# A change to a kernel

A Trainium2 kernel in raw Bass. Each change is traced through the code before it is run; then its result is given, and at the end why.

## The inputs

The reference program's inputs, by name, type and shape:

~~~text
x: float32 [1354, 256]
adj: float32 [1354, 1354]
L0_gnn_Wq: float32 [256, 256]
L0_gnn_bq: float32 [256]
L0_gnn_Wk: float32 [256, 256]
L0_gnn_bk: float32 [256]
L0_gnn_Wv: float32 [256, 256]
L0_gnn_bv: float32 [256]
L1_gnn_W_sa: float32 [256, 256]
L1_gnn_a_sa: float32 [1, 512]
L1_gnn_W_gcnb: float32 [256, 256]
L1_gnn_b_gcnb: float32 [256]
L1_gnn_Wa: float32 [1, 512]
L1_gnn_ba: float32 [1]
L1_gnn_Wb: float32 [1, 512]
L1_gnn_bb: float32 [1]
L2_gnn_W: float32 [256, 256]
L2_gnn_b: float32 [256]
L3_gnn_W: float32 [256, 256]
L3_gnn_U: float32 [256, 256]
~~~

## The kernel

This version passes the check below. Parts that the changes do not touch are left out, as marked.

~~~python
from contextlib import ExitStack
import concourse.bass as bass
from concourse import mybir
ALU = mybir.AluOpType
ACT = mybir.ActivationFunctionType
F32 = mybir.dt.float32
F32R = mybir.dt.float32r
AX_X = mybir.AxisListType.X
P = 128
N = 1354
D = 256
C = D // P
NB = -(-N // P)
NP = NB * P
LAST = N - (NB - 1) * P
W = D + 2
WA = D + 4
BANK = 512
SCORE_CHUNKS = [(0, 452), (452, 452), (904, N - 904)]
PAIRS = (NB + 1) // 2
XB = 3
PER_BANK = 4
P_CHUNKS = [(b * BANK, min((b + 1) * BANK, N)) for b in range(XB)]
# ... lines 24 to 29 stand in the diff
    with ExitStack() as ctx:
        def sb(name, shape, dt=F32):
            return ctx.enter_context(nc.sbuf_tensor(name, shape, dt))
        def ps(name, shape):
            return ctx.enter_context(nc.psum_tensor(name, shape, F32))
        def sem(name):
            return ctx.enter_context(nc.semaphore(name))
        def f(ap):
            return ap.bitcast(F32)
        def tiles(ap):
            return ap.rearrange("p (t m) -> p t m", m=P)
        x_sb = sb("x_sb", [P, NB, D])
        adjT_sb = sb("adjT_sb", [P, NB, NB * P])
        hT_hi = sb("hT_hi", [P, NB * W], F32R)
        hT_lo = sb("hT_lo", [P, NB * W], F32R)
        v_hi = sb("v_hi", [P, NB, W], F32R)
        v_lo = sb("v_lo", [P, NB, W], F32R)
        wa_hi = sb("wa_hi", [P, C, WA], F32R)
        wa_lo = sb("wa_lo", [P, C, WA], F32R)
        wb_hi = sb("wb_hi", [P, C, W], F32R)
        wb_lo = sb("wb_lo", [P, C, W], F32R)
        wl_hi = sb("wl_hi", [P, C, P], F32R)
        wl_lo = sb("wl_lo", [P, C, P], F32R)
        wv_sb = sb("wv_sb", [P, C, W])
# ... lines 54 to 59 stand in the diff
        cols_sb = sb("cols_sb", [P, 6, C])
        wlr = sb("wlr", [P, C, 2])
        bqk = sb("bqk", [P, C])
        bqc = sb("bqc", [P, 1])
        bq_rep = sb("bq_rep", [P, C, P])
        ident = sb("ident", [P, P])
        a_buf = [sb(f"a_buf{u}", [P, NP]) for u in range(2)]
        m_buf = [sb(f"m_buf{u}", [P, NP], F32R) for u in range(2)]
        s_buf = sb("s_buf", [P, NP])
        p_buf = sb("p_buf", [P, NP])
# ... lines 70 to 77 left out
        vb_buf = sb("vb_buf", [P, 2, D])
        stats = sb("stats", [P, 6])
# ... lines 80 to 83 left out
        mr_all = sb("mr_all", [P, NB, 2])
        right_all = sb("right_all", [P, NB])
        ext_all = sb("ext_all", [P, NB, 2])
        ones = sb("ones", [P, 1])
        r_all = sb("r_all", [P, NB])
# ... lines 89 to 104 left out
        g = [t[:, :].rearrange("p (b w) -> p b w", w=W) for t in (hT_hi, hT_lo)]
        slb = a_buf[0]
        s_pair = [s_buf, a_buf[1]]
        def h_block(i, layer):
# ... lines 109 to 121 stand in the diff
        ps_x = ps("ps_x", [P, XB, BANK])
        ps_o = ps("ps_o", [P, BANK])
        ps_t = ps("ps_t", [P, BANK])
        ps_pair = [ps_o, ps_t]
        ps_xa = [ps_o[:, :], ps_s[:, 0, :]]
        ps_xb = [ps_t[:, :], ps_s[:, 1, :]]
        ps_left = [ps_s[:, 2, :], ps_x[:, 2, :]]
        x_in = [sem(f"x_in{part}") for part in range(len(X_PARTS))]
        w_in, v_in, lw_in, adjT_in = (sem(n) for n in ("w_in", "v_in", "lw_in", "adjT_in"))
        w2_in, w3_in = sem("w2_in"), sem("w3_in")
        adj_in = [sem("adj_in0"), sem("adj_in1")]
        out_sent = sem("out_sent")
# ... lines 134 to 139 stand in the diff
        proj_done, biased = sem("proj_done"), sem("biased")
        vhi_done, vlo_done = sem("vhi_done"), sem("vlo_done")
        t_done, thi_done, tlo_done = sem("t_done"), sem("thi_done"), sem("tlo_done")
        scored, added, maxed, shifted, nb_done = (sem("scored"), sem("added"), sem("maxed"), sem("shifted"),
                                                  sem("nb_done"))
        exp_done, p_done, p_end_done, pt_done = sem("exp_done"), sem("p_done"), sem("p_end_done"), sem("pt_done")
        phi_done, plo_done, agg_done = sem("phi_done"), sem("plo_done"), sem("agg_done")
        hi_used, hi1_used, ahi_used = sem("hi_used"), sem("hi1_used"), sem("ahi_used")
        rinv_done, x_added = sem("rinv_done"), sem("x_added")
        rstd_set = sem("rstd_set")
        bv_added, half_added, summed = sem("bv_added"), sem("half_added"), sem("summed")
        eye_added, mask3_done = sem("eye_added"), sem("mask3_done")
        sums_done, masked_done, leaky_done, exp1_done = (sem("sums_done"), sem("masked_done"), sem("leaky_done"),
                                                         sem("exp1_done"))
        nonzero_done, deg_mm = sem("nonzero_done"), sem("deg_mm")
# ... lines 155 to 167 left out
        def wait(eng, s, value):
            if not (isinstance(value, int) and value <= 0):
                eng.wait_ge(s, value + 1 if any(s is t for t in from_one) else value)
# ... lines 171 to 180 left out
        def products(eng, out_ap, lhs, rhs, first, last, skip=False):
            eng.matmul(out_ap, lhs[0], rhs[0], start=first, stop=False, skip_group_check=skip)
            eng.matmul(out_ap, lhs[0], rhs[1], start=False, stop=False, skip_group_check=skip)
            return eng.matmul(out_ap, lhs[1], rhs[0], start=False, stop=last, skip_group_check=skip)
# ... lines 185 to 202 stand in the diff
                    if not isinstance(i, int) or i >= 2:
                        wait_apart(sp, added, 3 * i - 3)
                        wait_apart(sp, nonzero_done, i - 1)
                elif not isinstance(i, int) or i >= 2:
                    wait(sp, p_done, (XB - 1) * (i - 1))
                    wait_apart(sp, p_end_done, i - 1)
                sp.dma_start(a_buf[u][:, 0:N], adj[bass.ds(i * P, P), :]).then_inc(adj_in[u], 16)
            def adj_last(a):
                if a == 0:
                    wait(sp, added, 3 * (NB - 2))
                    wait(sp, nonzero_done, NB - 2)
                else:
                    wait(sp, p_done, (XB - 1) * (NB - 2))
                    wait(sp, p_end_done, NB - 2)
# ... lines 217 to 230 stand in the diff
            sp.wait_ge(w_lo_set, 5)
            sp.dma_start(w3_sb, w3.rearrange("(c p) n -> p c n", p=P)).then_inc(w3_in, 16)
            sp.wait_ge(exp1_done, NB)
            adj_rows(0, 0, 0, 1)
            adj_rows(1, 1, 0, 1)
            with sp.Fori(1, (NB - 1) // 2, 1) as k:
# ... lines 237 to 239 left out
            def send(i):
                wait(sp, x_added, NB + i + 1)
                sp.dma_start(out[bass.ds(i * P, P), :], x_sb[:, i, :]).then_inc(out_sent, 16)
            with sp.Fori(0, NB - 1, 1) as i:
                send(i)
            wait(sp, x_added, 2 * NB)
# ... lines 246 to 248 left out
        def _(pool):
# ... lines 250 to 263 left out
            for part, (b0, b1) in enumerate(X_PARTS):
                b1 = NB if part == len(X_PARTS) - 1 else b1
                wait(pool, mv_done, b1)
                pool.tensor_scalar(mr_all[:, b0:b1, 1], mr_all[:, b0:b1, 1], EPS, None, ALU.add)
                pool.tensor_scalar(mr_all[:, b0:b1, 0], mr_all[:, b0:b1, 0], -1.0, None,
                                   ALU.mult).then_inc(veps_set, 1)
                pool.wait_ge(veps_set, part + 1)
                pool.tensor_tensor(mr_all[:, b0:b1, 1], mr_all[:, b0:b1, 1], mhalf[:, 0:1].broadcast_to((P, b1 - b0)),
                                   ALU.pow).then_inc(rstd_set, 1)
                pool.wait_ge(rstd_set, part + 1)
                pool.tensor_tensor(mr_all[:, b0:b1, 0], mr_all[:, b0:b1, 0], mr_all[:, b0:b1, 1],
                                   ALU.mult).then_inc(ln_done, b1 - b0)
            def count(i, rows):
                wait(pool, counted, i + 1)
                wait(pool, nonzero_done, i + 1)
                pool.tensor_tensor(cnt[0:rows, 0:N], f(cnt[0:rows, 0:N]), f(m_tmp[0:rows, 0:N]),
                                   ALU.add).then_inc(counted, 1)
# ... lines 281 to 286 stand in the diff
                count(i + 1, P)
                ln(i, NB)
# ... lines 289 to 293 left out
            pool.tensor_scalar(x_sb[:, :, :], x_sb[:, :, :], 0.5, None, ALU.add).then_inc(half_added, 1)
# ... lines 295 to 337 left out
            def times_s(i, u):
                for b, (at, end) in enumerate(P_CHUNKS[:-1]):
                    wait(pool, exp_done, XB * (NB + i) + b + 1)
                    pool.tensor_tensor(p_buf[:, at:end], p_buf[:, at:end], a_buf[u][:, at:end],
                                       ALU.mult).then_inc(p_done, 1)
# ... lines 343 to 350 left out
            pool.tensor_tensor(a_buf[0][:, (NB - 1) * P:N], a_buf[0][:, (NB - 1) * P:N], ident[:, 0:LAST],
                               ALU.add).then_inc(eye_added, 1)
            times_s(NB - 2, 1)
            times_s(NB - 1, 0)
# ... lines 355 to 361 stand in the diff
                if layer in (1, 2) and i >= 3:
                    wait(act, proj_done, layer * NB + i - 2)
                act.activation(h_block(i, layer)[0], ps_x[:, i % 2, 0:D].rearrange("p (c n) -> p c n", c=C),
                               ACT.Relu).then_inc(hhi_done, 1)
            def z(i, layer):
# ... lines 367 to 369 left out
                act.activation(z_buf[:, i % 2, :], x_sb[:, i, :], ACT.Identity, bias=mr_all[:, i, 0:1],
                               scale=mr_all[:, i, 1:2]).then_inc(z_done, 1)
            def project_ahead(layer):
# ... lines 373 to 379 stand in the diff
                else:
                    wait(act, proj_done, layer * NB + i + 1)
# ... lines 382 to 394 stand in the diff
                        values(i - 1, layer)
                    if i + 4 < NB:
                        z(i + 4, layer)
            def t_hi_part(pair, n, a):
                wait(act, t_done, a * PAIRS + pair + 1)
                for c in range(C):
                    src = ps_t[:, c * D:c * D + n]
                    if a == 0:
                        ins = act.activation(t_hi[:, c, 0:n], src, ACT.Identity, bias=bqk[:, c:c + 1])
                    else:
                        ins = act.activation(t_hi[:, c, 0:n], src, ACT.Copy)
                ins.then_inc(thi_done, 1)
            def exp(i, u, a):
                wait(act, nb_done, a * NB + i + 1)
                wait(act, pt_done, XB * (a * NB + i))
                for b, (at, end) in enumerate(P_CHUNKS):
                    act.activation(p_buf[:, at:end], s_buf[:, at:end], ACT.Exp, bias=nb[:, 0:1],
                                   scale=1.0 if a else 2.0, accum_out=rowsum3[:, u, b:b + 1]).then_inc(exp_done, 1)
            def p_hi_part(i, a):
                for b in range(XB):
                    n = min(PER_BANK, NB - PER_BANK * b) * P
                    wait(act, pt_done, XB * (a * NB + i) + b + 1)
                    if b == 0:
# ... lines 418 to 426 stand in the diff
                    exp(i + 1, 1, a)
                    t_hi_part(k + 1, 2 * P, a)
                    p_hi_part(i + 1, a)
                    exp(i + 2, 0, a)
                p_hi_part(NB - 3, a)
                exp(NB - 2, 1, a)
                t_hi_part(PAIRS - 1, P, a)
                p_hi_part(NB - 2, a)
                exp(NB - 1, 0, a)
# ... lines 436 to 455 stand in the diff
                act.activation(at_hi[:, :], adjT_sb[:, i, :], ACT.Copy).then_inc(ahi_done, 1)
            act.wait_ge(adjT_in, 16)
            adj_hi(0)
            project_all(1)
            def exp1(i, u):
# ... lines 461 to 463 left out
                act.activation(pt_hi[:, :], s_pair[u][:, :], ACT.Exp, scale=-1.0 / TINY).then_inc(phi1_done, 1)
                act.activation(p_buf[:, :], s_pair[u][:, :], ACT.Exp, scale=-1.0 / TINY).then_inc(exp1_done, 1)
# ... lines 466 to 492 left out
                step1(2 * k + 1, 1)
                step1(2 * k + 2, 0)
# ... lines 495 to 511 stand in the diff
            def split_w(dst, src, hi, n):
                dve.wait_ge(w_hi_set, n)
                dve.tensor_tensor(dst, src, f(hi), ALU.subtract).then_inc(w_lo_set, 1)
            def ln_stats(i, base):
                wait_apart(dve, mv_done, base + i)
                dve.bn_stats(stats[:, :], x_sb[:, i, :]).then_inc(stats_done, 1)
                wait(dve, ln_done, base + i)
                wait_apart(dve, stats_done, base + i + 1)
                dve.bn_aggr(mv[:, :], stats[:, :]).then_inc(mv_done, 1)
            def h_lo_part(i, layer):
                wait(dve, hhi_done, layer * NB + i + 1)
                hi, lo = h_block(i, layer)
                dve.scalar_tensor_tensor(out=lo, in0=ps_x[:, i % 2, 0:D].rearrange("p (c n) -> p c n", c=C),
                                         scalar=0.0, in1=f(hi), op0=ALU.max, op1=ALU.subtract).then_inc(hlo_done, 1)
            def bias(i):
# ... lines 527 to 558 stand in the diff
                        v_lo_part(i - 1, layer)
                    if i + 2 < NB:
                        h_lo_part(i + 2, layer)
            def t_lo_part(pair, n, a):
                wait(dve, thi_done, a * PAIRS + pair + 1)
                for c in range(C):
                    src = ps_t[:, c * D:c * D + n]
                    if a == 0:
                        ins = dve.scalar_tensor_tensor(out=t_lo[:, c, 0:n], in0=src, scalar=bqk[:, c:c + 1],
                                                       in1=f(t_hi[:, c, 0:n]), op0=ALU.add, op1=ALU.subtract)
                    else:
                        ins = dve.tensor_tensor(t_lo[:, c, 0:n], src, f(t_hi[:, c, 0:n]), ALU.subtract)
                ins.then_inc(tlo_done, 1)
# ... lines 572 to 616 left out
            def add_out(i, u, a):
                wait(dve, exp_done, XB * (a * NB + i) + XB)
                wait(dve, rinv_done, a * NB + i)
                dve.tensor_reduce(rowsum[:, :], rowsum3[:, u, :], AX_X, ALU.add).then_inc(summed, 1)
# ... lines 621 to 625 left out
                dve.scalar_tensor_tensor(out=x_sb[:, i, :], in0=ps_o[:, 0:D], scalar=rinv[:, 0:1], in1=x_sb[:, i, :],
                                         op0=ALU.mult, op1=ALU.add).then_inc(x_added, 1)
# ... lines 628 to 639 stand in the diff
                    i = 2 * k
                    p_lo_part(i, a)
                    add_adj(i + 1, 1, k, a)
                    mask_rows(i + 2, 0, k + 1, a)
                    t_lo_part(k + 1, 2 * P, a)
                    times_s(i + 1, 1, a)
                    add_out(i, 0, a)
                    p_lo_part(i + 1, a)
                    add_adj(i + 2, 0, k + 1, a)
                    mask_rows(i + 3, 1, k + 1, a)
                    times_s(i + 2, 0, a)
                    add_out(i + 1, 1, a)
                p_lo_part(NB - 3, a)
                add_adj(NB - 2, 1, (NB - 2) // 2, a)
                mask_rows(NB - 1, 0, (NB - 1) // 2, a)
                t_lo_part(PAIRS - 1, P, a)
                times_s(NB - 2, 1, a)
                add_out(NB - 3, 0, a)
                p_lo_part(NB - 2, a)
                add_adj(NB - 1, 0, (NB - 1) // 2, a)
                times_s(NB - 1, 0, a)
                add_out(NB - 2, 1, a)
                p_lo_part(NB - 1, a)
                if before_last:
                    before_last()
                add_out(NB - 1, 0, a)
            dve.memset(f(v_hi[:, :, D:D + 1]), 1.0)
            dve.memset(f(v_hi[:, :, D + 1:W]), 0.0)
            dve.memset(f(v_lo[:, :, D:W]), 0.0)
# ... lines 669 to 675 stand in the diff
            dve.tensor_copy(wg_sb[:, :, D + 1:W], cols_sb[:, 4, :].unsqueeze(2))
            dve.tensor_copy(wsa_sb[:, :, D + 1:D + 2], cols_sb[:, 3, :].unsqueeze(2))
# ... lines 678 to 723 stand in the diff
                dve.scalar_tensor_tensor(out=s_pair[u][:, :], in0=adjT_sb[:, i, :], scalar=0.0, in1=s_pair[u][:, :],
                                         op0=ALU.is_equal, op1=ALU.add).then_inc(masked_done, 1)
            def leaky(i, u):
                wait(dve, masked_done, i + 1)
                dve.scalar_tensor_tensor(out=s_pair[u][:, :], in0=s_pair[u][:, :], scalar=0.01, in1=s_pair[u][:, :],
                                         op0=ALU.mult, op1=ALU.max).then_inc(leaky_done, 1)
            def p1_lo(i):
                wait(dve, exp1_done, i + 1)
                wait(dve, xa_done, i)
                dve.tensor_tensor(pt_lo[:, :], p_buf[:, :], f(pt_hi[:, :]), ALU.subtract).then_inc(plo1_done, 1)
            def gates_in(i, u):
# ... lines 735 to 737 left out
                dve.tensor_tensor(zz[:, :], ps_xb[u][:, D:W], ext_all[:, i, :], ALU.add).then_inc(zz_done, 1)
# ... lines 739 to 793 left out
            def mask2(i, u):
                if not isinstance(i, int) or i >= 2:
                    wait(dve, agg2_done, i - 1)
                dve.tensor_scalar(m_buf[u][:, :], adjT_sb[:, i, :], 0.0, None, ALU.not_equal).then_inc(mask2_done, 1)
            def out2(i, u):
                wait(dve, agg2_done, i + 1)
                dve.scalar_tensor_tensor(out=x_sb[:, i, :], in0=ps_pair[u][:, 0:D], scalar=rdeg[:, bass.ds(i, 1)],
                                         in1=x_sb[:, i, :], op0=ALU.mult, op1=ALU.add).then_inc(x2_added, 1)
# ... lines 802 to 808 left out
                    mask2(2 * k + u + 1, 1 - u)
                    out2(2 * k + u, u)
# ... lines 811 to 849 stand in the diff
                if i >= 2:
                    wait(pe, hlo_done, layer * NB + i - 1)
                u = i % 2
                for c in range(C):
# ... lines 854 to 864 stand in the diff
                    wa = wa_hi[:, c, :], wa_lo[:, c, :]
# ... lines 866 to 882 stand in the diff
                for i in range(NB):
# ... lines 884 to 889 stand in the diff
                    for c in range(C):
                        ins = products(pe, ps_t[:, m * D:m * D + n],
                                       (wa_hi[:, c, m * P:(m + 1) * P], wa_lo[:, c, m * P:(m + 1) * P]),
                                       (hT[0][:, c, bass.ds(at, n)], hT[1][:, c, bass.ds(at, n)]), c == 0, c == C - 1)
                ins.then_inc(t_done, 1)
            def score(i, u, pair, a):
                wait(pe, tlo_done, a * PAIRS + pair + 1)
                mine = slice(u * P, (u + 1) * P)
                for n, (at, size) in enumerate(SCORE_CHUNKS):
                    wait(pe, added, 3 * (a * NB + i - 1) + n + 1)
                    for c in range(C):
                        ins = products(pe, ps_s[:, n, 0:size], (t_hi[:, c, mine], t_lo[:, c, mine]),
                                       (hT[0][:, c, at:at + size], hT[1][:, c, at:at + size]), c == 0, c == C - 1)
                    ins.then_inc(scored, 1)
            def transpose_p(i, a):
                for b in range(XB):
# ... lines 906 to 913 left out
                    for t in range(n):
                        j = PER_BANK * b + t
                        ins = pe.transpose(ps_x[:, b, t * P:(t + 1) * P], p_buf[:, j * P:(j + 1) * P], ident[:, :])
                    ins.then_inc(pt_done, 1)
            def weighted(out_ap, p, v, wait_lo, hi_sem):
                for j in range(NB):
                    at = slice(j * P, (j + 1) * P)
                    pe.matmul(out_ap, p[0][:, at], v[0](j), start=(j == 0), stop=False)
                    ins = pe.matmul(out_ap, p[0][:, at], v[1](j), start=False, stop=False)
                ins.then_inc(hi_sem, 1)
                wait_lo()
                for j in range(NB):
                    ins = pe.matmul(out_ap, p[1][:, j * P:(j + 1) * P], v[0](j), start=False, stop=(j == NB - 1))
                return ins
            def aggregate(i, a):
                wait(pe, x_added, a * NB + i)
# ... lines 930 to 938 stand in the diff
                    i = 2 * k
                    score(i + 1, 1, k, a)
                    make_t(k + 1, 2 * P * (k + 1), 2 * P, a)
                    aggregate(i, a)
                    transpose_p(i + 1, a)
                    score(i + 2, 0, k + 1, a)
                    aggregate(i + 1, a)
                    transpose_p(i + 2, a)
                score(NB - 2, 1, PAIRS - 2, a)
                make_t(PAIRS - 1, (NB - 1) * P, P, a)
                aggregate(NB - 3, a)
                transpose_p(NB - 2, a)
                score(NB - 1, 0, PAIRS - 1, a)
# ... lines 952 to 959 stand in the diff
                wait(pe, ahi_done, i + 1)
                if later:
                    wait(pe, t2_done, i - 1)
                    wait(pe, zz_done, 2 * i - 2)
                weighted(ps_xb[u][:, 0:W], (at_hi, at_lo), (lambda j: g[0][:, j, :], lambda j: g[1][:, j, :]),
# ... lines 965 to 968 left out
                weighted(ps_xa[u][:, 0:W], (pt_hi, pt_lo), (lambda j: v_hi[:, j, :], lambda j: v_lo[:, j, :]),
                         lambda: wait(pe, plo1_done, i + 1), hi1_used).then_inc(xa_done, 1)
            wait(pe, vlo_done, 3 * NB)
            aggregate1(0, 0)
            pe.wait_ge(counted, NB + 1)
            for j in range(NB):
                w = min(P, N - j * P)
                ins = pe.matmul(ps_x[0:w, 2, j:j + 1], f(cnt[:, j * P:j * P + w]), ones[:, :], start=True, stop=True)
            ins.then_inc(deg_mm, 1)
# ... lines 978 to 983 left out
            project_all(2, 6)
            def aggregate2(i, u, k):
                wait(pe, mask2_done, i + 1)
                for j in range(NB):
                    for part in (v_hi, v_lo):
                        ins = pe.matmul(ps_pair[u][:, 0:D], m_buf[u][:, j * P:(j + 1) * P], part[:, j, 0:D],
                                        start=(j == 0 and part is v_hi), stop=(j == NB - 1 and part is v_lo))
# ... lines 991 to 997 stand in the diff
    import numpy as _np
    import concourse.bacc as _bacc
# ... lines 1000 to 1026 left out
~~~

## The check

Each version is built for the chip and then run in the instruction-level simulator with its race detector on. The run must end, and the outputs must be finite and agree with the reference within bounds. A version can fail by a data race, a semaphore race, a deadlock, NaN or inf, wrong values, a read of memory that it has not written, or a refusal by the build. The simulator fills memory that was never written with NaN and refuses most reads of bytes that still belong to an earlier tile. The race detector takes semaphore waits and drains, with what follows from them, as order. Queue order serves between TensorE's matmuls and transposes, except in the row-tile case below; on another engine it does not order a compute instruction's write after an earlier compute instruction's read, whatever the distance. It also counts as data races, when nothing orders them, two engines on one PSUM bank and 32-partition quadrant, reads included; two matmuls from different row tiles of one tiling mode into one bank and quadrant; and two Pool instructions in which different Q7 cores both read or both write the same 16 partitions, the cores being counted from each operand's start partition. A wait on an engine's compute instruction covers its earlier compute instructions. Most reads of SBUF or PSUM bytes last written under another tensor's name are refused, padding included.

## Change 1, to the kernel above

~~~diff
--- before.py
+++ after.py
@@ -24,6 +24,7 @@
 X_PARTS = [(0, 3), (3, 7), (7, NB - 1)]
 EPS = 1e-5
 BIG = 3.0e38
+T_STEP = NB - 2
 TINY = 2.0 ** -60
 HALF_SCALE = 0.5 * D ** -0.5
 def graph_layers_kernel(nc, x, adj, adjT, wq, wk, wvT, wsa, wgcn, w2, w3, w3T, u3T, asa, cols, rows, eye, out):
@@ -54,6 +55,7 @@
         wsa_sb = sb("wsa_sb", [P, C, WA])
         wg_sb = sb("wg_sb", [P, C, W])
         gram = sb("gram", [P, C, D])
+        x_stats = sb("x_stats", [P, NB, 6])
         wl_sb = sb("wl_sb", [P, C, P])
         asa_sb = sb("asa_sb", [P, 2, D])
         rows_sb = sb("rows_sb", [P, 3 * D + 2])
@@ -109,13 +111,16 @@
             if layer in (0, 3):
                 return [t[:, :, i * P:(i + 1) * P] for t in hT]
             return [t[:, i % 3, :, :] for t in (h_hi, h_lo)]
+        def v_bank(i, layer):
+            return ps_s[:, i % 2 if layer == 1 else i % 3, :]
         m_tmp, cnt = m_buf
         w2_sb, w3_sb = wv_sb[:, :, 0:D], wg_sb[:, :, 0:D]
         t_hi, t_lo = [h[:, 0:2, :, :].rearrange("p a c n -> p (a c n)").rearrange("p (c n) -> p c n", c=C)
                       for h in (h_hi, h_lo)]
         t1_buf = vb_buf[:, 0, :]
-        wq_sb, wk_sb = [p_buf[:, n * C * D:(n + 1) * C * D].rearrange("p (c n) -> p c n", c=C) for n in range(2)]
-        w3T_sb, u3T_sb = [s_buf[:, n * C * D:(n + 1) * C * D].rearrange("p (c n) -> p c n", c=C) for n in range(2)]
+        wq_sb, wk_sb, w3T_sb, u3T_sb, gq, uw = [
+            adjT_sb[:, n // 2, (n % 2) * C * D:(n % 2 + 1) * C * D].rearrange("p (c n) -> p c n", c=C)
+            for n in range(6)]
         bv_row, b2_row, bg_row, bab = rows_sb[:, 0:D], rows_sb[:, D:2 * D], rows_sb[:, 2 * D:3 * D], rows_sb[:, 3 * D:]
         bq_col, bk_col = cols_sb[:, 0, :], cols_sb[:, 1, :]
         ps_s = ps("ps_s", [P, 3, BANK])
@@ -134,6 +139,7 @@
         passed = sem("passed")
         consts_set, pads_set, ident_in = sem("consts_set"), sem("pads_set"), sem("ident_in")
         prep_mm, prep_cp, prep_v = sem("prep_mm"), sem("prep_cp"), sem("prep_v")
+        cols_in, wv_in, uw_set, gram_set = sem("cols_in"), sem("wv_in"), sem("uw_set"), sem("gram_set")
         w_hi_set, w_lo_set = sem("w_hi_set"), sem("w_lo_set")
         stats_done, mv_done, veps_set, ln_done = sem("stats_done"), sem("mv_done"), sem("veps_set"), sem("ln_done")
         z_done, zt_done, hhi_done, hlo_done = sem("z_done"), sem("zt_done"), sem("hhi_done"), sem("hlo_done")
@@ -185,18 +191,26 @@
         block = ctx.enter_context(nc.Block())
         @block.sync
         def _(sp):
-            for part, (b0, b1) in enumerate(X_PARTS):
+            def weight(dst, src, signal):
+                sp.dma_start(dst, src.rearrange("(c p) n -> p c n", p=P)).then_inc(signal, 16)
+            def x_part(part):
+                b0, b1 = X_PARTS[part]
                 sp.dma_start(x_sb[:, b0:b1, :],
                              x[b0 * P:b1 * P, :].rearrange("(b p) d -> p b d", p=P)).then_inc(x_in[part], 16)
+            sp.dma_start(cols_sb[:, :, :], cols).then_inc(cols_in, 16)
+            x_part(0)
+            weight(wq_sb[:, :, :], wq, w_in)
+            weight(wk_sb[:, :, :], wk, w_in)
+            x_part(1)
+            weight(wv_sb[:, :, 0:D], wvT, wv_in)
+            sp.dma_start(ident[:, :], eye).then_inc(ident_in, 16)
+            x_part(2)
             sp.wait_ge(pads_set, 1)
             sp.dma_start(x_sb[0:LAST, NB - 1, :], x[(NB - 1) * P:N, :]).then_inc(x_in[-1], 16)
-            for dst, src in ((wq_sb, wq), (wk_sb, wk)):
-                sp.dma_start(dst[:, :, :], src.rearrange("(c p) n -> p c n", p=P)).then_inc(w_in, 16)
-            sp.dma_start(wv_sb[:, :, 0:D], wvT.rearrange("(c p) n -> p c n", p=P)).then_inc(w_in, 16)
-            sp.dma_start(cols_sb[:, :, :], cols).then_inc(v_in, 16)
+            weight(w3T_sb[:, :, :], w3T, lw_in)
+            weight(u3T_sb[:, :, :], u3T, lw_in)
             sp.dma_start(rows_sb[:, :], rows.partition_broadcast(P)).then_inc(v_in, 16)
             sp.dma_start(asa_sb[:, :, :], asa.partition_broadcast(P)).then_inc(v_in, 16)
-            sp.dma_start(ident[:, :], eye).then_inc(ident_in, 16)
             def adj_rows(i, u, half, a):
                 base = 6 * a if u == 0 else 5 * a
                 if a == 0:
@@ -217,14 +231,14 @@
                 sp.dma_start(a_buf[0][0:LAST, 0:N], adj[(NB - 1) * P:N, :]).then_inc(adj_in[0], 16)
             adj_rows(0, 0, 0, 0)
             adj_rows(1, 1, 0, 0)
-            for dst, src in ((w3T_sb, w3T), (u3T_sb, u3T)):
-                sp.dma_start(dst[:, :, :], src.rearrange("(c p) n -> p c n", p=P)).then_inc(lw_in, 16)
-            for dst, src in ((wsa_sb, wsa), (wg_sb, wgcn)):
-                sp.dma_start(dst[:, :, 0:D], src.rearrange("(c p) n -> p c n", p=P)).then_inc(lw_in, 16)
+            weight(wsa_sb[:, :, 0:D], wsa, v_in)
+            weight(wg_sb[:, :, 0:D], wgcn, v_in)
             with sp.Fori(1, (NB - 1) // 2, 1) as k:
                 for u in range(2):
                     adj_rows(2 * k + u, u, k, 0)
             adj_last(0)
+            sp.wait_ge(prep_mm, 4)
+            sp.wait_ge(w_lo_set, 2)
             sp.dma_start(adjT_sb[:, :, :], adjT.rearrange("b p n -> p b n")).then_inc(adjT_in, 16)
             sp.wait_ge(w_lo_set, 2)
             sp.dma_start(w2_sb, w2.rearrange("(c p) n -> p c n", p=P)).then_inc(w2_in, 16)
@@ -281,6 +295,7 @@
             pool.memset(f(cnt[:, :]), 0.0).then_inc(counted, 1)
             count(0, P)
             wait(pool, z_done, NB)
+            pool.wait_ge(v_in, 64)
             pool.tensor_tensor(x_sb[:, :, :], x_sb[:, :, :], bv_row.unsqueeze(1).broadcast_to((P, NB, D)),
                                ALU.add).then_inc(bv_added, 1)
             with pool.Fori(0, NB - 2, 1) as i:
@@ -355,7 +370,7 @@
         @block.scalar
         def _(act):
             start_counts(act, th_done, t1_done)
-            def split_w(dst, src, n):
+            def split_w(dst, src):
                 act.activation(dst, src, ACT.Copy).then_inc(w_hi_set, 1)
             def h_hi_part(i, layer):
                 wait(act, zt_done, layer * NB + i + 1)
@@ -373,7 +388,7 @@
                 z(0, layer)
                 z(1, layer)
             def values(i, layer):
-                u = i % 2
+                u, bank = i % 2, v_bank(i, layer)
                 if layer == 2:
                     wait(act, biased, i + 1)
                     act.activation(v_hi[:, i, 0:D], vb_buf[:, u, :], ACT.Copy).then_inc(vhi_done, 1)
@@ -382,13 +397,15 @@
                     if layer == 1:
                         act.activation(slb[:, i * P:(i + 1) * P], ps_left[u][:, 0:P], ACT.Copy, scale=TINY)
                         act.activation(g[0][:, i, :], ps_pair[u][:, 0:W], ACT.Copy).then_inc(vhi_done, 1)
-                    act.activation(v_hi[:, i, 0:D], ps_s[:, u, 0:D], ACT.Copy).then_inc(vhi_done, 1)
-            def project_all(layer):
+                    act.activation(v_hi[:, i, 0:D], bank[:, 0:D], ACT.Copy).then_inc(vhi_done, 1)
+            def project_all(layer, others={}):
                 h_hi_part(0, layer)
                 z(2, layer)
                 h_hi_part(1, layer)
                 z(3, layer)
                 for i in range(NB + 1):
+                    if i in others:
+                        others[i]()
                     if i + 2 < NB:
                         h_hi_part(i + 2, layer)
                     if i >= 1:
@@ -418,9 +435,10 @@
                         wait(act, hi_used, a * NB + i)
                         wait(act, plo_done, XB * (a * NB + i))
                     act.activation(pt_hi[:, b * BANK:b * BANK + n], ps_x[:, b, 0:n], ACT.Copy).then_inc(phi_done, 1)
-            def attention(a, before_last=None):
-                t_hi_part(0, 2 * P, a)
+            def attention(a, after_first=None, before_last=None):
                 exp(0, 0, a)
+                if after_first:
+                    after_first()
                 with act.Fori(0, (NB - 3) // 2, 1) as k:
                     i = 2 * k
                     p_hi_part(i, a)
@@ -436,20 +454,29 @@
                 if before_last:
                     before_last()
                 p_hi_part(NB - 1, a)
-            act.wait_ge(prep_cp, 4)
-            split_w(wa_hi[:, :, 0:D], gram[:, :, :], 0)
-            split_w(wb_hi[:, :, :], wv_sb[:, :, :], 0)
             project_ahead(0)
-            project_all(0)
+            act.wait_ge(prep_cp, 3)
+            act.wait_ge(wv_in, 16)
+            split_w(wb_hi[:, :, :], wv_sb[:, :, :])
+            def split_gq():
+                act.wait_ge(prep_cp, 4)
+                split_w(wa_hi[:, :, 0:D], gq)
+            project_all(0, {2: split_gq, T_STEP + 1: lambda: t_hi_part(0, 2 * P, 0)})
+            act.wait_ge(prep_mm, 3)
+            act.activation(uw, ps_o[:, :].rearrange("p (c n) -> p c n", c=C), ACT.Copy).then_inc(uw_set, 1)
             def weights1():
                 act.wait_ge(prep_v, 6)
                 wait(act, proj_done, NB)
                 act.wait_ge(t_done, PAIRS)
-                split_w(wa_hi[:, :, :], wsa_sb[:, :, :], 0)
-                split_w(wb_hi[:, :, :], wg_sb[:, :, :], 0)
-                split_w(wl_hi[:, :, :], wl_sb[:, :, :], 0)
+                split_w(wa_hi[:, :, :], wsa_sb[:, :, :])
+                split_w(wb_hi[:, :, :], wg_sb[:, :, :])
+                split_w(wl_hi[:, :, :], wl_sb[:, :, :])
                 project_ahead(1)
-            attention(0, weights1)
+            def set_gram():
+                act.wait_ge(prep_mm, 4)
+                act.activation(gram[:, :, :], ps_o[:, :].rearrange("p (c n) -> p c n", c=C),
+                               ACT.Copy).then_inc(gram_set, 1)
+            attention(0, set_gram, weights1)
             def adj_hi(i):
                 wait(act, ahi_used, i)
                 wait(act, alo_done, i)
@@ -495,17 +522,17 @@
             step1(NB - 2, 1)
             act.wait_ge(w2_in, 16)
             wait(act, proj_done, 2 * NB)
-            split_w(wa_hi[:, :, 0:D], w2_sb[:, :, :], 0)
+            split_w(wa_hi[:, :, 0:D], w2_sb[:, :, :])
             step1(NB - 1, 0)
             project_ahead(2)
             project_all(2)
             wait(act, proj_done, 3 * NB)
-            act.wait_ge(prep_cp, 6)
+            act.wait_ge(gram_set, 1)
             act.wait_ge(w3_in, 16)
-            split_w(wa_hi[:, :, 0:D], gram[:, :, :], 0)
-            split_w(wb_hi[:, :, 0:D], w3_sb[:, :, :], 0)
+            split_w(wa_hi[:, :, 0:D], gram[:, :, :])
+            split_w(wb_hi[:, :, 0:D], w3_sb[:, :, :])
             project_ahead(3)
-            project_all(3)
+            project_all(3, {T_STEP + 1: lambda: t_hi_part(0, 2 * P, 1)})
             attention(1)
         @block.vector
         def _(dve):
@@ -527,32 +554,34 @@
                 u = i % 2
                 wait(dve, proj_done, 2 * NB + i + 1)
                 wait(dve, vlo_done, 3 * NB + i - 1)
-                dve.tensor_tensor(vb_buf[:, u, :], ps_s[:, u, 0:D], b2_row, ALU.add).then_inc(biased, 1)
+                dve.tensor_tensor(vb_buf[:, u, :], v_bank(i, 2)[:, 0:D], b2_row, ALU.add).then_inc(biased, 1)
             def v_lo_part(i, layer):
-                u = i % 2
+                u, bank = i % 2, v_bank(i, layer)
                 if layer == 1:
                     wait(dve, vhi_done, NB + 2 * i + 1)
                     dve.tensor_tensor(g[1][:, i, :], ps_pair[u][:, 0:W], f(g[0][:, i, :]), ALU.subtract).then_inc(
                         vlo_done, 1)
                     wait(dve, vhi_done, NB + 2 * i + 2)
-                    dve.tensor_scalar(right_all[:, bass.ds(i, 1)], ps_s[:, u, D:D + 1], TINY, None, ALU.mult)
-                    dve.tensor_tensor(ext_all[:, i, :], ps_s[:, u, D + 1:D + 3], bab, ALU.add)
-                    dve.tensor_tensor(v_lo[:, i, 0:D], ps_s[:, u, 0:D], f(v_hi[:, i, 0:D]),
+                    dve.tensor_scalar(right_all[:, bass.ds(i, 1)], bank[:, D:D + 1], TINY, None, ALU.mult)
+                    dve.tensor_tensor(ext_all[:, i, :], bank[:, D + 1:D + 3], bab, ALU.add)
+                    dve.tensor_tensor(v_lo[:, i, 0:D], bank[:, 0:D], f(v_hi[:, i, 0:D]),
                                       ALU.subtract).then_inc(vlo_done, 1)
                 elif layer in (0, 3):
                     wait(dve, vhi_done, (4 * NB if layer else 0) + i + 1)
                     if layer == 0:
-                        dve.tensor_scalar(r_all[:, i:i + 1], ps_s[:, u, D:D + 1], bqc[:, 0:1], None, ALU.add)
-                    dve.tensor_tensor(v_lo[:, i, 0:D], ps_s[:, u, 0:D], f(v_hi[:, i, 0:D]),
+                        dve.tensor_scalar(r_all[:, i:i + 1], bank[:, D:D + 1], bqc[:, 0:1], None, ALU.add)
+                    dve.tensor_tensor(v_lo[:, i, 0:D], bank[:, 0:D], f(v_hi[:, i, 0:D]),
                                       ALU.subtract).then_inc(vlo_done, 1)
                 else:
                     wait(dve, vhi_done, 3 * NB + i + 1)
                     dve.tensor_tensor(v_lo[:, i, 0:D], vb_buf[:, u, :], f(v_hi[:, i, 0:D]),
                                       ALU.subtract).then_inc(vlo_done, 1)
-            def project_all(layer):
+            def project_all(layer, others={}):
                 h_lo_part(0, layer)
                 h_lo_part(1, layer)
                 for i in range(NB + 1):
+                    if i in others:
+                        others[i]()
                     if i >= 1 and layer == 2:
                         bias(i - 1)
                     if i >= 1:
@@ -628,12 +657,13 @@
                 if a == 0:
                     wait_apart(dve, x_added, i + 1)
                     ln_stats(i, NB)
-            def attention(a, before_last=None):
-                t_lo_part(0, 2 * P, a)
+            def attention(a, after_first=None, before_last=None):
                 mask_rows(0, 0, 0, a)
                 add_adj(0, 0, 0, a)
                 mask_rows(1, 1, 0, a)
                 times_s(0, 0, a)
+                if after_first:
+                    after_first()
                 if a == 0:
                     dve.wait_ge(bv_added, 1)
                 with dve.Fori(0, (NB - 3) // 2, 1) as k:
@@ -669,7 +699,7 @@
             dve.memset(wv_sb[:, :, D + 1:W], 0.0)
             dve.memset(deg[:, :], 1.0)
             dve.memset(ones[:, :], 1.0)
-            dve.wait_ge(v_in, 48)
+            dve.wait_ge(cols_in, 16)
             for c in range(C):
                 dve.tensor_copy(bq_rep[:, c, :], bq_col[:, c:c + 1].broadcast_to((P, P)))
             dve.tensor_copy(wg_sb[:, :, D:D + 1], cols_sb[:, 2, :].unsqueeze(2))
@@ -678,46 +708,48 @@
             dve.tensor_copy(wsa_sb[:, :, D + 2:D + 3], cols_sb[:, 5, :].unsqueeze(2))
             dve.memset(wsa_sb[:, :, D + 3:WA], 0.0).then_inc(prep_v, 1)
             start_counts(dve, rinv_done, plo_done, mv_done, vlo_done, x_added, hlo_done, t2_done, zz_done)
-            for part, (b0, b1) in enumerate(X_PARTS):
+            def x_part_stats(part):
+                b0, b1 = X_PARTS[part]
                 final = part == len(X_PARTS) - 1
+                b1 = NB if final else b1
                 dve.wait_ge(x_in[part], 32 if final else 16)
-                for i in range(b0, NB if final else b1):
-                    wait(dve, mv_done, i)
-                    dve.bn_stats(stats[:, :], x_sb[:, i, :]).then_inc(stats_done, 1)
+                for i in range(b0, b1):
+                    dve.bn_stats(x_stats[:, i, :], x_sb[:, i, :]).then_inc(stats_done, 1)
+                for i in range(b0, b1):
                     dve.wait_ge(stats_done, i + 1)
-                    dve.bn_aggr(mr_all[:, i, :], stats[:, :]).then_inc(mv_done, 1)
+                    dve.bn_aggr(mr_all[:, i, :], x_stats[:, i, :]).then_inc(mv_done, 1)
+            x_part_stats(0)
             dve.wait_ge(prep_mm, 1)
-            dve.tensor_scalar(gram[:, :, :], ps_s[:, 0, :].rearrange("p (c n) -> p c n", c=C), HALF_SCALE, None,
+            dve.tensor_scalar(wv_sb[:, :, D:D + 1], ps_x[:, 2, 0:C].unsqueeze(2), HALF_SCALE, None,
                               ALU.mult).then_inc(prep_cp, 1)
-            dve.wait_ge(prep_mm, 2)
-            dve.tensor_scalar(wv_sb[:, :, D:D + 1], ps_s[:, 1, 0:C].unsqueeze(2), HALF_SCALE, None,
-                              ALU.mult).then_inc(prep_cp, 1)
-            dve.tensor_scalar(bqk[:, :], ps_s[:, 1, C:2 * C], HALF_SCALE, None, ALU.mult).then_inc(prep_cp, 1)
-            dve.tensor_scalar(bqc[:, :], ps_s[:, 1, 2 * C:2 * C + 1], HALF_SCALE, None, ALU.mult).then_inc(prep_cp, 1)
-            dve.wait_ge(prep_mm, 3)
-            dve.tensor_copy(u3T_sb[:, :, :], ps_s[:, 2, :].rearrange("p (c n) -> p c n", c=C)).then_inc(prep_cp, 1)
-            split_w(wa_lo[:, :, 0:D], gram[:, :, :], wa_hi[:, :, 0:D], 1)
-            split_w(wb_lo[:, :, :], wv_sb[:, :, :], wb_hi[:, :, :], 2)
-            dve.wait_ge(prep_mm, 4)
-            dve.wait_ge(w_lo_set, 1)
-            dve.tensor_copy(gram[:, :, :], ps_x[:, 2, :].rearrange("p (c n) -> p c n", c=C)).then_inc(prep_cp, 1)
-            dve.wait_ge(lw_in, 64)
-            for c in range(C):
-                for s in range(2):
-                    dve.wait_ge(prep_v, 1 + 2 * c + s)
-                    dve.tensor_tensor_reduce(vb_buf[:, s, :], wsa_sb[:, c, 0:D],
-                                             asa_sb[:, s, :], 1.0, 0.0, ALU.mult, ALU.add,
-                                             wlr[:, c, s:s + 1]).then_inc(prep_v, 1)
-            project_all(0)
-            dve.wait_ge(prep_v, 5)
-            dve.tensor_copy(wl_sb[:, :, :], wlr[:, :, 0:1].broadcast_to((P, C, P)))
-            dve.tensor_copy(wsa_sb[:, :, D:D + 1], wlr[:, :, 1:2]).then_inc(prep_v, 1)
+            dve.tensor_scalar(bqk[:, :], ps_x[:, 2, C:2 * C], HALF_SCALE, None, ALU.mult).then_inc(prep_cp, 1)
+            dve.tensor_scalar(bqc[:, :], ps_x[:, 2, 2 * C:2 * C + 1], HALF_SCALE, None, ALU.mult).then_inc(prep_cp, 1)
+            x_part_stats(1)
+            split_w(wb_lo[:, :, :], wv_sb[:, :, :], wb_hi[:, :, :], 1)
+            x_part_stats(2)
+            def set_gq():
+                dve.wait_ge(prep_mm, 2)
+                dve.tensor_scalar(gq, ps_o[:, :].rearrange("p (c n) -> p c n", c=C), HALF_SCALE, None,
+                                  ALU.mult).then_inc(prep_cp, 1)
+            project_all(0, {1: set_gq, 4: lambda: split_w(wa_lo[:, :, 0:D], gq, wa_hi[:, :, 0:D], 2),
+                            T_STEP + 1: lambda: t_lo_part(0, 2 * P, 0)})
+            def weights1():
+                dve.wait_ge(v_in, 64)
+                for c in range(C):
+                    for s in range(2):
+                        dve.wait_ge(prep_v, 1 + 2 * c + s)
+                        dve.tensor_tensor_reduce(vb_buf[:, s, :], wsa_sb[:, c, 0:D],
+                                                 asa_sb[:, s, :], 1.0, 0.0, ALU.mult, ALU.add,
+                                                 wlr[:, c, s:s + 1]).then_inc(prep_v, 1)
+                dve.wait_ge(prep_v, 5)
+                dve.tensor_copy(wl_sb[:, :, :], wlr[:, :, 0:1].broadcast_to((P, C, P)))
+                dve.tensor_copy(wsa_sb[:, :, D:D + 1], wlr[:, :, 1:2]).then_inc(prep_v, 1)
             def ahead1():
                 dve.wait_ge(prep_v, 6)
                 split_w(wa_lo[:, :, :], wsa_sb[:, :, :], wa_hi[:, :, :], 3)
                 split_w(wb_lo[:, :, :], wg_sb[:, :, :], wb_hi[:, :, :], 4)
                 split_w(wl_lo[:, :, :], wl_sb[:, :, :], wl_hi[:, :, :], 5)
-            attention(0, ahead1)
+            attention(0, weights1, ahead1)
             project_all(1)
             def masked(i, u):
                 wait(dve, sums_done, i + 1)
@@ -811,39 +843,29 @@
             split_w(wa_lo[:, :, 0:D], gram[:, :, :], wa_hi[:, :, 0:D], 7)
             split_w(wb_lo[:, :, 0:D], w3_sb[:, :, :], wb_hi[:, :, 0:D], 8)
             out2(NB - 1, 0)
-            project_all(3)
+            project_all(3, {T_STEP + 1: lambda: t_lo_part(0, 2 * P, 1)})
             attention(1)
         @block.tensor
         def _(pe):
             start_counts(pe, agg_done, proj_done, agg2_done, hi_used, hi1_used, ahi_used)
-            pe.wait_ge(w_in, 48)
-            for m in range(C):
-                for c in range(C):
-                    ins = pe.matmul(ps_s[:, 0, m * D:(m + 1) * D], wq_sb[:, c, m * P:(m + 1) * P], wk_sb[:, c, :],
-                                    start=(c == 0), stop=(c == C - 1))
-            ins.then_inc(prep_mm, 1)
+            def weight_product(out_ap, lhsT, rhs):
+                for m in range(C):
+                    for c in range(C):
+                        ins = pe.matmul(out_ap[:, m * D:(m + 1) * D], lhsT[:, c, m * P:(m + 1) * P], rhs[:, c, :],
+                                        start=(c == 0), stop=(c == C - 1))
+                ins.then_inc(prep_mm, 1)
+            pe.wait_ge(w_in, 32)
             pe.wait_ge(prep_v, 1)
             for m in range(C):
                 for col, (w, b) in ((m, (wq_sb, bk_col)), (C + m, (wk_sb, bq_col))):
                     for c in range(C):
-                        pe.matmul(ps_s[:, 1, col:col + 1], w[:, c, m * P:(m + 1) * P], b[:, c:c + 1],
+                        pe.matmul(ps_x[:, 2, col:col + 1], w[:, c, m * P:(m + 1) * P], b[:, c:c + 1],
                                   start=(c == 0), stop=(c == C - 1))
             for c in range(C):
-                ins = pe.matmul(ps_s[:, 1, 2 * C:2 * C + 1], bq_rep[:, c, :], bk_col[:, c:c + 1],
+                ins = pe.matmul(ps_x[:, 2, 2 * C:2 * C + 1], bq_rep[:, c, :], bk_col[:, c:c + 1],
                                 start=(c == 0), stop=(c == C - 1))
             ins.then_inc(prep_mm, 1)
-            pe.wait_ge(lw_in, 64)
-            for m in range(C):
-                for c in range(C):
-                    ins = pe.matmul(ps_s[:, 2, m * D:(m + 1) * D], u3T_sb[:, c, m * P:(m + 1) * P], w3T_sb[:, c, :],
-                                    start=(c == 0), stop=(c == C - 1))
-            ins.then_inc(prep_mm, 1)
-            pe.wait_ge(prep_cp, 5)
-            for m in range(C):
-                for c in range(C):
-                    ins = pe.matmul(ps_x[:, 2, m * D:(m + 1) * D], w3T_sb[:, c, m * P:(m + 1) * P], u3T_sb[:, c, :],
-                                    start=(c == 0), stop=(c == C - 1))
-            ins.then_inc(prep_mm, 1)
+            weight_product(ps_o, wq_sb, wk_sb)
             pe.wait_ge(ident_in, 16)
             def transpose_z(i, layer):
                 wait(pe, z_done, layer * NB + i + 1)
@@ -854,11 +876,12 @@
                     ins = pe.transpose(ps_x[:, u, c * P:(c + 1) * P], z_buf[:, u, c * P:(c + 1) * P], ident[:, :])
                 ins.then_inc(zt_done, 1)
             def project(i, layer):
-                u = i % 2
+                u, bank = i % 2, v_bank(i, layer)
                 wait(pe, hlo_done, layer * NB + i + 1)
-                if i >= 2:
-                    base = {0: 0, 1: NB, 2: 3 * NB, 3: 4 * NB}[layer]
-                    wait(pe, vlo_done, base + (2 if layer == 1 else 1) * (i - 1))
+                if layer == 1 and i >= 2:
+                    wait(pe, vlo_done, NB + 2 * (i - 1))
+                elif layer != 1 and i >= 3:
+                    wait(pe, vlo_done, {0: 0, 2: 3 * NB, 3: 4 * NB}[layer] + i - 2)
                 hi, lo = h_block(i, layer)
                 for c in range(C):
                     h = hi[:, c, :], lo[:, c, :]
@@ -866,17 +889,17 @@
                     wb = wb_hi[:, c, :], wb_lo[:, c, :]
                     a, b = (c == 0), (c == C - 1)
                     if layer == 0:
-                        ins = products(pe, ps_s[:, u, 0:W], h, wb, a, b)
+                        ins = products(pe, bank[:, 0:W], h, wb, a, b)
                     elif layer == 1:
-                        products(pe, ps_s[:, u, 0:WA], h, wa, a, b)
+                        products(pe, bank[:, 0:WA], h, wa, a, b)
                         products(pe, ps_pair[u][:, 0:W], h, wb, a, b)
                         ins = products(pe, ps_left[u][:, 0:P], (wl_hi[:, c, :], wl_lo[:, c, :]), h, a, b)
                     elif layer == 2:
-                        ins = products(pe, ps_s[:, u, 0:D], h, [w[:, 0:D] for w in wa], a, b)
+                        ins = products(pe, bank[:, 0:D], h, [w[:, 0:D] for w in wa], a, b)
                     else:
-                        ins = products(pe, ps_s[:, u, 0:D], h, [w[:, 0:D] for w in wb], a, b)
+                        ins = products(pe, bank[:, 0:D], h, [w[:, 0:D] for w in wb], a, b)
                 ins.then_inc(proj_done, 1)
-            def project_all(layer, weights):
+            def project_all(layer, weights, others={}):
                 transpose_z(0, layer)
                 transpose_z(1, layer)
                 pe.wait_ge(w_lo_set, weights)
@@ -884,6 +907,8 @@
                     if i + 2 < NB:
                         transpose_z(i + 2, layer)
                     project(i, layer)
+                    if i in others:
+                        others[i]()
             def make_t(pair, at, n, a):
                 wait(pe, tlo_done, a * PAIRS + pair)
                 for m in range(C):
@@ -930,9 +955,10 @@
                 wait(pe, phi_done, XB * (a * NB + i) + XB)
                 weighted(ps_o[:, 0:D], (pt_hi, pt_lo), (lambda j: v_hi[:, j, 0:D], lambda j: v_lo[:, j, 0:D]),
                          lambda: wait(pe, plo_done, XB * (a * NB + i) + XB), hi_used).then_inc(agg_done, 1)
-            def attention(a):
-                make_t(0, 0, 2 * P, a)
+            def attention(a, after_first=None):
                 score(0, 0, 0, a)
+                if after_first:
+                    after_first()
                 transpose_p(0, a)
                 wait(pe, vlo_done, 5 * NB if a else NB)
                 with pe.Fori(0, (NB - 3) // 2, 1) as k:
@@ -952,8 +978,18 @@
                 aggregate(NB - 2, a)
                 transpose_p(NB - 1, a)
                 aggregate(NB - 1, a)
-            project_all(0, 2)
-            attention(0)
+            def first_t(a):
+                pe.wait_ge(w_lo_set, 8 if a else 2)
+                make_t(0, 0, 2 * P, a)
+            project_all(0, 1, {T_STEP: lambda: first_t(0)})
+            pe.wait_ge(lw_in, 32)
+            pe.wait_ge(prep_cp, 4)
+            weight_product(ps_o, u3T_sb, w3T_sb)
+            def layer3_weights():
+                pe.wait_ge(uw_set, 1)
+                weight_product(ps_o, w3T_sb, uw)
+                pe.wait_ge(gram_set, 1)
+            attention(0, layer3_weights)
             project_all(1, 5)
             def aggregate1(i, u):
                 later = not isinstance(i, int) or i >= 2
@@ -991,7 +1027,7 @@
                 ins.then_inc(agg2_done, 1)
             wait(pe, vlo_done, 4 * NB)
             pairs(pe, NB, aggregate2)
-            project_all(3, 8)
+            project_all(3, 8, {T_STEP: lambda: first_t(1)})
             attention(1)
 _INS = ["x", "adj", "adjT", "wq", "wk", "wvT", "wsa", "wgcn", "w2", "w3", "w3T", "u3T", "asa", "cols", "rows", "eye"]
 def kernel(**inputs):
~~~

### Trace

1. Hunks in order.
- T_STEP = NB-2.
- x_stats is new, and v_bank rotates ps_s over three banks outside layer 1.
- wq, wk, w3T, u3T, gq and uw become views of adjT_sb.
- Semaphores cols_in, wv_in, uw_set and gram_set are new.
- SP loads are reordered, and adjT now waits on prep_mm 4 and w_lo_set 2.
- Pool waits v_in 64.
- ACT: split_w loses an argument, values uses v_bank, project_all takes `others`, t_hi_part(0) moves to step T_STEP+1, and uw and gram copies are added.
- DVE: the same t_lo_part move, x_part_stats, set_gq, and weights1 inside attention.
- PE: weight_product on ps_o, project waits on `i - 2`, make_t(0) moves after project(T_STEP), and layer3_weights is added.

2. Constants. N=1354 gives NB=11, NP=1408, LAST=74 and T_STEP=9. x_stats adds 11*6*4 = 264 bytes per partition, which is small. Each weight view is 512 columns at offset 0 or 512 of a 1408-wide block, so all six fit in adjT_sb blocks 0 to 2.

3. Does the adjT load overwrite weights still in use? wq and wk are read before prep_mm 2, and w3T, u3T and uw before prep_mm 4. gq is read by ACT and by DVE's second split (w_lo_set 2). SP waits `prep_mm, 4` and `w_lo_set, 2` first, and PE completes its products in order. Closed.

4. DMA totals. w_in gets wq and wk = 32. lw_in gets w3T and u3T = 32. v_in gets rows, asa, wsa and wg = 64. cols_in and wv_in get 16 each. Every wait asks for the full total. wv_sb column D is set by DVE and columns D+1:W are memset earlier on DVE. ACT waits prep_cp 3 and wv_in 16 before reading them.

5. Prep PSUM. The bias products write ps_x bank 2 while transposes use banks 0 and 1. DVE reads bank 2 after prep_mm 1. The q/k product goes to ps_o with prep_mm 2, and set_gq reads it and raises prep_cp to 4. The next ps_o product waits `prep_cp, 4`, the one after waits uw_set 1, and aggregates follow gram_set 1. These uses of ps_o are ordered.

6. Is there a deadlock in the new start? DVE does stats for blocks 0-2, then prep_mm 1, then stats 3-6, then the wb split. ACT runs z(0) and z(1), then prep_cp 3, then the wb_hi split (w_hi_set 1). DVE's `split_w(..., 1)` is met by it. set_gq at DVE step 1 needs only prep_mm 2. ACT step 2 waits prep_cp 4, then its wa split serves DVE step 4. DVE reaches step 1 after h_lo_part(2), fed by ACT's h_hi_part(2) at step 0. No cycle.

7. Is the moved first t a deadlock? PE runs project(9), then first_t(0) with w_lo_set 2, raising t_done to 1. ACT step 10 is t_hi_part and then values(9). DVE step 10 is t_lo_part and then v_lo_part(9). PE's project(9) needs vlo_done 7 and hlo_done 10. Both come from DVE steps up to 8, since h_lo_part(9) is at step 7. project(10) needs vlo_done 8 (step 8) and hlo_done 11 (h_lo_part(10), step 8). No cycle.

8. Bank rotation in layer 0. project(3) writes bank 0, last read for block 0, and waits vlo_done 1. project(9) writes bank 0, last read for block 6, and waits 7. project(10) writes bank 1, last read for block 7, and waits 8. In layer 2, `vlo_done` 3*NB+i-2 covers bias(i-3), which DVE issues before that v_lo_part. The rotation within project is sound.

9. What orders the first score after the last value reads? When project_all(0) ends, block 9 is in bank 0 (9%3), block 10 in bank 1 and block 8 in bank 2. PE then waits lw_in 32 and prep_cp 4, runs the product into ps_o, and enters attention(0), whose first call is now `score(0, 0, 0, a)`. It writes ps_s banks 0, 1 and 2.

10. Waits in score(0): `wait(pe, tlo_done, a * PAIRS + pair + 1)` is tlo_done 1. `wait(pe, added, 3 * (a * NB + i - 1) + n + 1)` gives -2, -1 and 0, and `wait` emits nothing for values <= 0. `wait(pe, vlo_done, ... NB)` stands after transpose_p(0), too late.

11. What does tlo_done 1 cover? In the old order t_lo_part(0) opened DVE's attention, behind every v_lo_part. Now it runs in DVE's project_all at i=10, before `v_lo_part(9)` of the same step and `v_lo_part(10)` of step 11. It therefore covers v_lo_part up to block 8 only. ACT's t_hi_part(0) likewise precedes values(9) and values(10).

12. Does another wait cover it? project(10) asks vlo_done 8, meaning blocks 0-7. prep_cp 4 was raised at DVE step 1. lw_in is a DMA count. PE has no further wait before the first score matmul. ps_s[:, 0, 0:452] is therefore overwritten while ACT `activation(v_hi[:, 9, 0:D], bank[:, 0:D])` and DVE `r_all` and `v_lo` for block 9 may still read bank 0, in the same quadrants. Bank 1 against block 10 is the same. The Trainium skill's PSUM page calls for semaphore guarding by bank × quadrant, since two engines there at once collide.

13. The second attention: score(0) with a=1 waits added from 31 up, met in the first attention, and tlo_done PAIRS+1, raised before v_lo_part(9). The same hole recurs.

14. Remaining places. t_hi and t_lo overlay h_hi and h_lo, used in layers 1 and 2 only, while layers 0 and 3 use hT. ps_t in layer 3 was last read by out2(9), which precedes the hlo_done increments PE waits for. DVE's weights1 sits before the Fori, and its prep_v waits 1 to 5 follow its own increments in order. bn_stats into separate x_stats slots, with `stats_done, i + 1` before bn_aggr, is ordered.

15. Forecast: the unordered pair of step 12 exists on every schedule, because no wait joins it, and it is met at the first score. No build refusal, deadlock or unwritten read was found before it. A race report is expected, with wrong values only a secondary possibility.

Verdict before the run: it fails with a data race (chance of passing: 4 in 100).

### Result

The version failed with a data race.

~~~text
PsumBankConflict: PSUM bank conflict (core 0): PE WRITE(ps_s) and the earlier Activation READ(ps_s) both use PSUM bank 0, partitions 0-31, and nothing orders them: the earlier instruction is Activation instruction #36 and engine PE is only synchronized with Activation instructions through #35.
Prior Instruction I-665 : ACT Activation wait:S[proj_done]>=11 out=[dt.float32r@v_hi_set+2322:[[2838, 128], [1, 256]]] in=[dt.float32@ps_s_set:[[1536, 128], [1, 256]], 0, 1, 0] func=ActivationFunctionType.Copy  update:S[vhi_done]++1
Current Instruction I-2674 :  PE Matmult wait:S[tlo_done]>=1 out=[dt.float32@ps_s_set:[[1536, 128], [1, 452]]] in=[dt.float32r@hT_hi_set:[[2838, 128], [1, 452]], dt.float32r@h_hi_set:[[768, 128], [1, 128]]] start_tensor_calc=True stop_tensor_calc=False tile_size=(128, 128) tile_position=(0, 0) 
~~~

## Trying a fix

Steps 9 to 13 found this fault. The message's Activation #36, covered only through #35, waits `proj_done` 11 and writes `v_hi` at element 2322 = 9 * 258, so it is block 9's `values` read of bank 0. PE's 452-column write is the first score matmul, held only by `tlo_done` 1.

~~~diff
--- before.py
+++ after.py
@@ -957,9 +957,9 @@
                          lambda: wait(pe, plo_done, XB * (a * NB + i) + XB), hi_used).then_inc(agg_done, 1)
             def attention(a, after_first=None):
+                wait(pe, vlo_done, 5 * NB if a else NB)
                 score(0, 0, 0, a)
                 if after_first:
                     after_first()
                 transpose_p(0, a)
-                wait(pe, vlo_done, 5 * NB if a else NB)
                 with pe.Fori(0, (NB - 3) // 2, 1) as k:
                     i = 2 * k
~~~

The last `vlo_done` follows every DVE read of `ps_s`, and DVE reached it through `vhi_done`, so ACT's reads of blocks 9 and 10 are covered in both attentions. The totals NB and 5 * NB already stood in the code. Neither `values(10)` nor `v_lo_part(10)` needs a score, so no cycle arises. What remains is a second fault hidden behind the first, likeliest in the left-out use of `ps_s` bank 2 before layer 2, or around the moved weights. Chance of passing: 85 in 100.

The patched version passed the check.

The run confirms that the moved wait removes the reported race and exposes no other fault in the simulator; the patched version was not run on a chip. It cures the fault. Given up is overlap: `score`'s first chunk, in bank 0, now waits for block 10 too, which sits in bank 1. A finer repair could wait per chunk inside `score`. The early `make_t` and the first `ps_o` product before `attention` keep their places.

## Why change 1 failed

The rule that decides the case is the check's: two engines on one PSUM bank and 32-partition quadrant must be ordered, reads included.

Before the change `t_lo_part(0, 2 * P, a)` opened DVE's attention, behind every `v_lo_part`, so the `tlo_done` wait in `score` also protected the banks.

The Trainium skill's PSUM page says such a collision raises an error and mostly gives the reader wrong data, so on a chip the values read could be wrong whenever the accesses meet.

The trace in hindsight. The forecast of a data race was right. Steps 11 and 12 decided it, and both hold: `tlo_done` 1 reaches only block 8, and no other PE wait covers `values(9)` before the first score matmul. The bank 1 case against block 10 and the repeat in the second attention (step 13) were not reported, since the run stopped first; the patched version closes both with the moved wait. Its pass also supports the no-deadlock findings of steps 6 and 7 in the simulator.

To carry over. When a producer step is moved ahead of the last iterations of an earlier phase, recount what its semaphore still implies for every consumer that relied on it. Here the first score reused PSUM banks whose last readers had been covered only through that position.
